# A change to a kernel

A Trainium2 kernel in Tile. Each change is traced through the code before it is run; then its result is given, and at the end why.

## The inputs

The reference program's inputs, by name, type and shape:

~~~text
x: float32 [3327, 256]
adj: float32 [3327, 3327]
L0_gnn_W: float32 [256, 256]
L0_gnn_b: float32 [256]
L0_ffn_Wg: float32 [8, 256]
L0_ffn_bg: float32 [8]
L0_ffn_W1: float32 [8, 1024, 256]
L0_ffn_b1: float32 [8, 1024]
L0_ffn_W2: float32 [8, 256, 1024]
L0_ffn_b2: float32 [8, 256]
L1_gnn_W_proj: float32 [256, 256]
L1_gnn_b_proj: float32 [256]
L1_gnn_W_gcn: float32 [256, 256]
L1_gnn_b_gcn: float32 [256]
L1_ffn_router_w: float32 [8, 256]
L1_ffn_w1: float32 [8, 256, 256]
L1_ffn_b1: float32 [8, 256]
L1_ffn_w2: float32 [8, 256, 256]
L1_ffn_b2: float32 [8, 256]
~~~

## The kernel

This version passes the check below. Parts that the changes do not touch are left out, as marked.

~~~python
from contextlib import ExitStack
import concourse.bass as bass
import concourse.tile as tile
from concourse import mybir
from concourse._compat import with_exitstack
from concourse.bass import ds, ts
from concourse.masks import make_identity
F32 = mybir.dt.float32
BF16 = mybir.dt.bfloat16
I32 = mybir.dt.int32
AF = mybir.ActivationFunctionType
ALU = mybir.AluOpType
AX = mybir.AxisListType
PSUM = bass.MemoryType.PSUM
SP = mybir.EngineType.SP
N = 3327
P = 128
NT = 26
NP = NT * P
D = 256
DC = D // P
E = 8
H = 1024
PW = 256
NPAN = NP // PW
# ... lines 26 to 31 stand in the diff
SB = 256
SG = SB // P
AWAY = 4 * SB
NB = (K * NP + E * (SB - 1)) // SB
WT, ID = D, D + 1
# ... lines 37 to 42 stand in the diff
def gnn_moe_two_layers(
    ctx: ExitStack,
    tc: tile.TileContext,
    x_in: bass.AP,
    adjT: bass.AP,
    adj: bass.AP,
    g0_w: bass.AP,
    g0_b: bass.AP,
    f0_wgT: bass.AP,
    f0_bg: bass.AP,
    f0_w1T: bass.AP,
    f0_b1: bass.AP,
    f0_w2T: bass.AP,
    f0_b2: bass.AP,
    g1_wp: bass.AP,
    g1_bp: bass.AP,
    g1_wg: bass.AP,
    g1_bg: bass.AP,
    f1_rT: bass.AP,
    f1_w1: bass.AP,
    f1_b1: bass.AP,
    f1_w2: bass.AP,
    f1_b2: bass.AP,
    out: bass.AP,
):
    nc = tc.nc
    const = ctx.enter_context(tc.tile_pool(name="const", bufs=1))
    state = ctx.enter_context(tc.tile_pool(name="state", bufs=1))
    work = ctx.enter_context(tc.tile_pool(name="work", bufs=3))
    dram = ctx.enter_context(tc.tile_pool(name="dram", bufs=1, space=bass.MemoryType.DRAM))
    psh = ctx.enter_context(tc.tile_pool(name="psh", bufs=2, space=PSUM))
# ... lines 74 to 79 stand in the diff
        nc.sync.dma_start(out=x[:, t : t + n, :], in_=x_in[:, t : t + n, :])
    ident = const.tile([P, P], F32, name="ident")
    make_identity(nc, ident)
    ones = const.tile([P, 1], F32, name="ones")
    nc.gpsimd.memset(ones, 1.0)
    ones_sq = const.tile([P, P], BF16, name="ones_sq")
    nc.gpsimd.memset(ones_sq, 1.0)
    before = const.tile([P, P], BF16, name="before")
    nc.gpsimd.memset(before, 1.0)
    nc.gpsimd.affine_select(
        out=before,
        in_=before,
        compare_op=ALU.is_gt,
        fill=0.0,
        base=0,
        pattern=[[1, P]],
        channel_multiplier=-1,
    )
    lower = const.tile([P, E, E], F32, name="lower")
    nc.gpsimd.memset(lower, 0.0)
    upto = const.tile([P, E, E], F32, name="upto")
# ... lines 101 to 104 left out
        nc.gpsimd.memset(upto[:, e, 0 : e + 1], 1.0)
    which = const.tile([P, K, E], F32, name="which")
    for k in range(K):
        nc.gpsimd.memset(which[:, k, :], float(k))
    def counting(name, n, step):
        i = const.tile([P, n], I32, name=name + "_i")
        nc.gpsimd.iota(i, pattern=[[step, n]], base=0, channel_multiplier=0)
        f = const.tile([P, n], F32, name=name)
        nc.vector.tensor_copy(f, i)
        return f
    starts = counting("starts", E, NP)
    blocks = counting("blocks", NB, 1)
    slots = counting("slots", NB, SB)
    rows = counting("rows", NP // SB, SB)
    ids_i = const.tile([P, NT, K], I32, name="ids_i")
# ... lines 120 to 133 stand in the diff
        for o in earlier:
            tc.add_manual_dep(later.ins, o.ins.name, after, reason="same rows of DRAM")
    def by_feature(name, w):
        t = const.tile([P, DC, w.shape[1]], F32, name=name)
        nc.gpsimd.dma_start(out=t, in_=w.rearrange("(c p) n -> p c n", p=P))
        return t
    def on_all_partitions(name, b):
        t = const.tile([P, b.shape[1]], F32, name=name)
        nc.gpsimd.dma_start(out=t, in_=b.partition_broadcast(P))
        return t
    def plain(name, a):
        t = const.tile(list(a.shape), F32, name=name)
        nc.gpsimd.dma_start(out=t, in_=a)
        return t
    g0_w_sb = by_feature("g0_w_sb", g0_w)
    g0_b_sb = on_all_partitions("g0_b_sb", g0_b[0:1, :])
    f0_wg_sb = by_feature("f0_wg_sb", f0_wgT)
    f0_bg_sb = on_all_partitions("f0_bg_sb", f0_bg[0:1, :])
    g1_wp_sb = by_feature("g1_wp_sb", g1_wp)
    g1_bp_sb = plain("g1_bp_sb", g1_bp)
    g1_wg_sb = by_feature("g1_wg_sb", g1_wg)
    g1_bg_sb = on_all_partitions("g1_bg_sb", g1_bg[0:1, :])
    f1_r_sb = by_feature("f1_r_sb", f1_rT)
    def statistics(t0, n):
        st = work.tile([P, n, 6], F32, name="ln_st")
        mv = work.tile([P, n, 2], F32, name="ln_mv")
        for g in range(n):
            nc.vector.bn_stats(out=st[:, g, :], in_=x[:, t0 + g, :])
            nc.vector.bn_aggr(out=mv[:, g, :], in_=st[:, g, :])
        ve = work.tile([P, n], F32, name="ln_ve")
        nc.vector.tensor_scalar(ve, mv[:, :, 1], EPS, None, ALU.add)
        half = work.tile([P, n], I32, name="ln_half")
        nc.vector.tensor_scalar(half, ve.bitcast(I32), 1, None, ALU.logical_shift_right)
        guess = work.tile([P, n], I32, name="ln_guess")
        nc.vector.tensor_scalar(guess, half, -1.0, float(0x5F3759DF), ALU.mult, ALU.add)
        rs = guess.bitcast(F32)
        nw = work.tile([P, n], F32, name="ln_nw")
        for _ in range(3):
            nc.vector.scalar_tensor_tensor(nw, rs, -0.5, rs, ALU.mult, ALU.mult)
            nc.vector.tensor_tensor(nw, nw, ve, ALU.mult)
            nc.vector.scalar_tensor_tensor(rs, nw, 1.5, rs, ALU.add, ALU.mult)
        return mv, rs
    def layernorm(t0, n, stats=None, at=0):
        mv, rs = stats or statistics(t0, n)
        xn = work.tile([P, n, K, RW], F32, name="xn")
        xnT = work.tile([P, DC, n * P], F32, name="xnT")
        pt = pst.tile([P, DC, n * P], F32, name="pt", tag="pt")
        for g in range(n):
            nc.vector.tensor_scalar(
                xn[:, g, 0, 0:D], x[:, t0 + g, :], mv[:, at + g, 0:1], rs[:, at + g : at + g + 1],
                ALU.subtract, ALU.mult,
            )
            for c in range(DC):
# ... lines 187 to 193 stand in the diff
                ps, lhsT=lhsT[:, c, :], rhs=w_sb[:, c, :], start=(c == 0), stop=(c == DC - 1)
            )
        nc.scalar.copy(s[:, i, :], ps)
    def add_relu(x_tile, ps, b_sb):
        t = work.tile([P, D], F32, name="gnn_t")
        nc.vector.tensor_tensor(t, ps, b_sb, ALU.add)
        nc.vector.scalar_tensor_tensor(x_tile, t, 0.0, x_tile, ALU.max, ALU.add)
# ... lines 201 to 219 stand in the diff
                    for c in range(CJ):
                        j = k * CJ + c
                        nc.tensor.matmul(
                            ps[it],
                            lhsT=chunks[k][:, c, ts(it, P)],
                            rhs=s[:, j, :],
                            start=(j == 0),
                            stop=(j == NT - 1),
                        )
            for it in range(PW // P):
                add_relu(x[:, pan * (PW // P) + it, :], ps[it], b_sb)
            after(pan)
    def rows_of(a, t0, n):
        return a[t0 * P : (t0 + n) * P, :].rearrange("(n p) d -> p n d", p=P)
    def logits(n, xnT, w_sb):
        pg = pst.tile([P, n, E], F32, name="pg", tag="pt")
        for g in range(n):
            for c in range(DC):
                nc.tensor.matmul(
                    pg[:, g, :],
                    lhsT=xnT[:, c, ts(g, P)],
                    rhs=w_sb[:, c, :],
                    start=(c == 0),
                    stop=(c == DC - 1),
                )
        return pg
    def top_two(sc, n):
        mine = sc.unsqueeze(3).to_broadcast([P, n, E, E])
        others = sc.unsqueeze(2).to_broadcast([P, n, E, E])
        gt = work.tile([P, n, E, E], F32, name="rt_gt")
        eq = work.tile([P, n, E, E], F32, name="rt_eq")
        nc.vector.tensor_tensor(gt, others, mine, ALU.is_gt)
        nc.vector.tensor_tensor(eq, others, mine, ALU.is_equal)
        nc.vector.tensor_tensor(
            eq, eq, lower.unsqueeze(1).to_broadcast([P, n, E, E]), ALU.mult
        )
        nc.vector.tensor_tensor(gt, gt, eq, ALU.add)
        rank = work.tile([P, n, E], F32, name="rt_rank")
        nc.vector.tensor_reduce(rank, gt, AX.X, ALU.add)
        both = work.tile([P, n, E], BF16, name="rt_both")
        nc.vector.tensor_scalar(both, rank, float(K), None, ALU.is_lt)
        sel = work.tile([P, n, K, E], F32, name="rt_sel")
        nc.vector.tensor_tensor(
            sel,
            rank.unsqueeze(2).to_broadcast([P, n, K, E]),
            which.unsqueeze(1).to_broadcast([P, n, K, E]),
            ALU.is_equal,
        )
        return sel, chosen(sel, sc, n), both
    def chosen(sel, values, n):
        m = work.tile([P, n, K, E], F32, name="rt_m")
        nc.vector.tensor_tensor(
            m, sel, values.unsqueeze(2).to_broadcast([P, n, K, E]), ALU.mult
# ... lines 273 to 276 left out
    def weights0(xn, xnT, n):
        pg = logits(n, xnT, f0_wg_sb)
        sc = work.tile([P, n, E], F32, name="rt_sc")
        nc.vector.tensor_tensor(
            sc, pg, f0_bg_sb.unsqueeze(1).to_broadcast([P, n, E]), ALU.add
        )
        sel, top, both = top_two(sc, n)
        d = work.tile([P, n], F32, name="rt_d")
        nc.vector.tensor_tensor(d, top[:, :, 1], top[:, :, 0], ALU.subtract)
        nc.scalar.activation(d, d, AF.Exp)
        w = xn[:, :, :, WT]
        nc.vector.tensor_scalar(w[:, :, 0], d, 1.0, None, ALU.add)
        nc.vector.reciprocal(w[:, :, 0], w[:, :, 0])
        nc.vector.tensor_tensor(w[:, :, 1], w[:, :, 0], d, ALU.mult)
        return sel, both
    def weights1(xn, xnT, n):
        pg = logits(n, xnT, f1_r_sb)
        m = work.tile([P, n], F32, name="rt_max")
        nc.vector.tensor_reduce(m, pg, AX.X, ALU.max)
        ex = work.tile([P, n, E], F32, name="rt_sc")
        nc.vector.tensor_tensor(
            ex, pg, m.unsqueeze(2).to_broadcast([P, n, E]), ALU.subtract
        )
        nc.scalar.activation(ex, ex, AF.Exp)
        sm = work.tile([P, n], F32, name="rt_sm")
        nc.vector.tensor_reduce(sm, ex, AX.X, ALU.add)
        nc.vector.reciprocal(sm, sm)
        nc.vector.tensor_tensor(ex, ex, sm.unsqueeze(2).to_broadcast([P, n, E]), ALU.mult)
        sel, top, both = top_two(ex, n)
        nc.vector.tensor_tensor(sm, top[:, :, 0], top[:, :, 1], ALU.add)
        nc.vector.tensor_scalar(sm, sm, 1e-12, None, ALU.max)
        nc.vector.reciprocal(sm, sm)
        nc.vector.tensor_tensor(
            xn[:, :, :, WT], top, sm.unsqueeze(2).to_broadcast([P, n, K]), ALU.mult
        )
        return sel, both
    def list_tokens(xn, sel, both, t0, n, xlist, group):
        nc.gpsimd.tensor_copy(xn[:, :, 1, 0:D], xn[:, :, 0, 0:D])
        nc.gpsimd.tensor_copy(xn[:, :, :, ID], ids[:, t0 : t0 + n, :])
        pr = pst.tile([P, n, E], F32, name="pr", tag="pt")
        for g in range(n):
            i = t0 + g
            nc.tensor.matmul(pr[:, g, :], lhsT=before, rhs=both[:, g, :], start=True, stop=False)
            nc.tensor.matmul(pr[:, g, :], lhsT=ones_sq, rhs=cum[:, i, :], start=False, stop=True)
            nc.vector.tensor_tensor(cum[:, i + 1, :], cum[:, i, :], both[:, g, :], ALU.add)
        row = work.tile([P, n, E], F32, name="rt_row")
        nc.vector.tensor_tensor(
            row, pr, starts.unsqueeze(1).to_broadcast([P, n, E]), ALU.add
        )
        idx = work.tile([P, n * K], I32, name="rt_idx")
        nc.vector.tensor_copy(idx, chosen(sel, row, n).rearrange("p n k -> p (n k)"))
# ... lines 328 to 336 stand in the diff
            out_offset=bass.IndirectOffsetOnAxis(ap=index, axis=0),
            in_=rows_,
            in_offset=None,
        )
# ... lines 341 to 353 stand in the diff
            rows.unsqueeze(1).to_broadcast([P, E, nr]),
            ALU.is_gt,
# ... lines 356 to 392 stand in the diff
        nc.vector.tensor_tensor(row, row, first, ALU.subtract)
# ... lines 394 to 447 stand in the diff
                for c in range(DC):
                    nc.tensor.transpose(pt[:, c, ts(g, P)], xb[:, g, ts(c, P)], ident)
            xT = pool.tile([P, DC, SB], F32, name="xT")
            nc.vector.tensor_copy(xT, pt)
            return xT
        def first(xT, w1, bb1):
            hT = pool.tile([P, hc_n, SB], F32, name="hT")
            for hc in range(hc_n):
                ps = psh.tile([P, SB], F32, name="ps_h", tag="ph")
                for c in range(DC):
                    nc.tensor.matmul(
                        ps,
                        lhsT=w1[:, c, ts(hc, P)],
                        rhs=xT[:, c, :],
                        start=(c == 0),
                        stop=(c == DC - 1),
# ... lines 464 to 475 stand in the diff
                    nc.tensor.matmul(
                        ps,
                        lhsT=hT[:, hc, ts(g, P)],
                        rhs=w2[:, hc, :],
                        start=(hc == 0),
                        stop=(hc == hc_n - 1),
                    )
                nc.vector.tensor_tensor(y[:, g, :], ps, bb2, ALU.add)
                nc.vector.tensor_scalar(
# ... lines 485 to 499 stand in the diff
            in_=ys[t0 * P * K : (t0 + n) * P * K, :].rearrange(
                "(n p k) d -> p n (k d)", p=P, k=K
            ),
        )
        follow(d, outputs)
        x_t = x[:, t0 : t0 + n, :]
        for k in range(K):
            nc.vector.tensor_tensor(x_t, x_t, yt[:, :, k * D : (k + 1) * D], ALU.add)
    xlist0 = dram.tile([E * NP, RW], F32, name="xlist0")
    xlist1 = dram.tile([E * NP, RW], F32, name="xlist1")
    ys0 = dram.tile([YROWS, D], F32, name="ys0")
# ... lines 511 to 618 stand in the diff
    with tc.For_i(0, NT, 1) as i:
        nc.sync.dma_start(out=f, in_=adj[ts(i, P), :])
        filtered(f)
        thr = pool.tile([P, 1], I32, name="thr")
        nc.vector.memset(thr, 0)
        cand = pool.tile([P, 1], I32, name="cand")
        cnt = pool.tile([P, 1], F32, name="cnt_k")
        enough = pool.tile([P, 1], I32, name="enough")
        for bit in range(29, -1, -1):
            nc.vector.tensor_scalar(cand, thr, 1 << bit, None, ALU.bitwise_or)
            nc.vector.tensor_scalar(
                junk, f, cand.bitcast(F32), None, ALU.is_ge, ALU.add, accum_out=cnt
            )
            nc.vector.tensor_scalar(enough, cnt, float(TOPK), None, ALU.is_ge)
# ... lines 633 to 637 left out
        nc.vector.tensor_scalar(junk, f, thr_f, None, ALU.is_gt, ALU.add, accum_out=cnt)
        nc.vector.tensor_scalar(room, cnt, -1.0, float(TOPK), ALU.mult, ALU.add)
        nc.vector.tensor_scalar(eq, f, thr_f, None, ALU.is_equal)
        lim = pool.tile([P, 1], F32, name="lim")
        nc.vector.memset(lim, 0.0)
        cand_l = pool.tile([P, 1], F32, name="cand_l")
        fits = pool.tile([P, 1], F32, name="fits")
        for bit in range(11, -1, -1):
            nc.vector.tensor_scalar(cand_l, lim, float(1 << bit), None, ALU.add)
            nc.vector.scalar_tensor_tensor(
                junk, iota, cand_l, eq, ALU.is_lt, ALU.mult, accum_out=cnt
            )
            nc.vector.tensor_tensor(fits, cnt, room, ALU.is_le)
            nc.vector.scalar_tensor_tensor(
                lim, fits, float(1 << bit), lim, ALU.mult, ALU.add
            )
# ... lines 654 to 660 stand in the diff
                nc.tensor.transpose(pt[:, g, :], f[:, ts(j + g, P)], ident)
            nc.scalar.copy(fT[:, j : j + 2, :], pt)
        ps = psy.tile([P, D], F32, name="ps_k", tag="py")
        for j in range(NT):
            nc.tensor.matmul(
                ps, lhsT=fT[:, j, :], rhs=s[:, j, :], start=(j == 0), stop=(j == NT - 1)
            )
        add_relu(x[:, ds(i, 1), :].rearrange("p a d -> p (a d)"), ps, b_sb)
def kernel(
    x,
    adj,
    L0_gnn_W,
    L0_gnn_b,
    L0_ffn_Wg,
# ... lines 675 to 688 left out
):
# ... lines 690 to 695 left out
    xp = np.zeros((NP, D), np.asarray(x).dtype)
    xp[:N] = x
    ap = np.zeros((NP, NP), np.asarray(adj).dtype)
    ap[:N, :N] = adj
    arrays = {
        "x": xp.reshape(NT, P, D).transpose(1, 0, 2),
        "adjT": ap.T.reshape(NCHUNK, CJ, P, NPAN, PW).transpose(3, 0, 2, 1, 4),
        "adj": ap,
        "g0_w": np.asarray(L0_gnn_W),
        "g0_b": np.asarray(L0_gnn_b).reshape(1, D),
        "f0_wgT": np.asarray(L0_ffn_Wg).T,
        "f0_bg": np.asarray(L0_ffn_bg).reshape(1, E),
        "f0_w1T": np.asarray(L0_ffn_W1).transpose(0, 2, 1),
        "f0_b1": columns(L0_ffn_b1, H // P),
        "f0_w2T": np.asarray(L0_ffn_W2).transpose(0, 2, 1),
        "f0_b2": np.asarray(L0_ffn_b2),
# ... lines 712 to 723 left out
    for name, a in arrays.items():
        a = np.ascontiguousarray(a)
        feeds[f"in_{name}"] = a
        args.append(
            nc.dram_tensor(
# ... lines 729 to 731 left out
    args.append(nc.dram_tensor("out_x", (NP, D), F32, kind="ExternalOutput").ap())
# ... lines 733 to 736 left out
~~~

## The check

Each version is built for the chip and then run in the instruction-level simulator with its race detector on. The run must end, and the outputs must be finite and agree with the reference within bounds. A version can fail by a data race, a semaphore race, a deadlock, NaN or inf, wrong values, a read of memory that it has not written, or a refusal by the build. The simulator fills memory that was never written with NaN and refuses most reads of bytes that still belong to an earlier tile. Tile gives a tile its slot at its first write; tiles of one tag take their slots in the order in which the code first writes them, while other ready work may be reordered; a deadlock over slots is found when the kernel is built.

## Change 1, to the kernel above

~~~diff
--- before.py
+++ after.py
@@ -26,6 +26,7 @@
 NCHUNK = 2
 CJ = NT // NCHUNK
 RING = 6
+PIECE = CJ * PW
 TOPK = 700
 EPS = 1e-5
 K = 2
@@ -37,6 +38,10 @@
 RW = D + 2
 SPARE = K * NP
 YROWS = SPARE + NB * SB + E * SB
+EARLY_PAN = NPAN - 2
+EARLY = 8
+LATE = NB - EARLY
+assert K * EARLY_PAN * PW >= E * (SB - 1) + EARLY * SB
 PAIRS = [(t, 2) for t in range(0, NT, 2)]
 FOURS = [(0, 2)] + [(t, 4) for t in range(2, NT, 4)]
 @with_exitstack
@@ -74,6 +79,8 @@
     psy = ctx.enter_context(tc.tile_pool(name="psy", bufs=4, space=PSUM))
     pst = ctx.enter_context(tc.tile_pool(name="pst", bufs=2, space=PSUM))
     x = state.tile([P, NT, D], F32, name="x")
+    s = state.tile([P, NT, D], F32, name="s")
+    ring = [state.tile([P, PIECE], F32, name=f"ring{i}") for i in range(RING)]
     cum = state.tile([P, NT + 1, E], BF16, name="cum")
     for t in range(0, NT, 4):
         n = min(4, NT - t)
@@ -120,14 +127,16 @@
     nc.gpsimd.iota(ids_i, pattern=[[K * P, NT], [1, K]], base=0, channel_multiplier=K)
     ids = const.tile([P, NT, K], F32, name="ids")
     nc.vector.tensor_copy(ids, ids_i)
-    spare_i = const.tile([P, NB, SG], I32, name="spare_i")
-    nc.gpsimd.iota(spare_i, pattern=[[SB, NB], [P, SG]], base=SPARE, channel_multiplier=1)
-    spare = const.tile([P, NB, SG], F32, name="spare")
+    spare_i = const.tile([P, LATE, SG], I32, name="spare_i")
+    nc.gpsimd.iota(spare_i, pattern=[[SB, LATE], [P, SG]], base=SPARE, channel_multiplier=1)
+    spare = const.tile([P, LATE, SG], F32, name="spare")
     nc.vector.tensor_copy(spare, spare_i)
     slot_i = const.tile([P, SG], I32, name="slot_i")
     nc.gpsimd.iota(slot_i, pattern=[[P, SG]], base=-AWAY, channel_multiplier=1)
     slot = const.tile([P, SG], F32, name="slot")
     nc.vector.tensor_copy(slot, slot_i)
+    early_table = const.tile([P, 2, EARLY], I32, name="early_table")
+    done = const.tile([P, E], F32, name="done")
     rows_written, outputs = [], []
     after = mybir.DependencyInfo(mybir.DependencyClass.Sync, mybir.DependencyReason.DATA)
     def follow(later, earlier):
@@ -187,7 +196,7 @@
                 nc.tensor.transpose(pt[:, c, ts(g, P)], xn[:, g, 0, ts(c, P)], ident)
         nc.scalar.copy(xnT, pt)
         return xn, xnT
-    def node_features(i, lhsT, w_sb, s):
+    def node_features(i, lhsT, w_sb):
         ps = psy.tile([P, D], F32, name="ps_s", tag="py")
         for c in range(DC):
             nc.tensor.matmul(
@@ -201,19 +210,19 @@
     def filtered(a):
         nc.vector.scalar_tensor_tensor(a, a, 0.0, a, ALU.max, ALU.mult)
         nc.scalar.activation(a, a, AF.Tanh)
-    def chunk_ring(pool):
-        return [pool.tile([P, CJ, PW], F32, name=f"adj_chunk{i}") for i in range(RING)]
-    def load_panel(ring, pan, prepare):
+    def piece(pan, k):
+        return ring[(pan * NCHUNK + k) % RING].rearrange("p (c w) -> p c w", w=PW)
+    def load_panel(pan, prepare):
         for k in range(NCHUNK):
-            a = ring[(pan * NCHUNK + k) % RING]
+            a = piece(pan, k)
             nc.sync.dma_start(out=a, in_=adjT[pan, k])
             prepare(pan, k, a)
-    def aggregate(ring, s, b_sb, prepare, after, loaded=0):
+    def aggregate(b_sb, prepare, after, loaded=0):
         for pan in range(NPAN):
             while loaded < min(pan + RING // NCHUNK, NPAN):
-                load_panel(ring, loaded, prepare)
+                load_panel(loaded, prepare)
                 loaded += 1
-            chunks = [ring[(pan * NCHUNK + k) % RING] for k in range(NCHUNK)]
+            chunks = [piece(pan, k) for k in range(NCHUNK)]
             ps = [psy.tile([P, D], F32, name="ps_g", tag="py") for _ in range(PW // P)]
             for k in range(NCHUNK):
                 for it in range(PW // P):
@@ -328,9 +337,9 @@
         for g in range(n):
             for k in range(K):
                 q = g * K + k
-                rows_written.append(
-                    scatter(xlist, idx[:, q : q + 1], xn[:, g, k, :], "rows" + group)
-                )
+                d = scatter(xlist, idx[:, q : q + 1], xn[:, g, k, :], "rows" + group)
+                tc.declare_no_dep(d.ins, group="early" + group, reason="not rows of full blocks")
+                rows_written.append(d)
     def scatter(a, index, rows_, group):
         d = nc.gpsimd.indirect_dma_start(
             out=a[:, :],
@@ -341,13 +350,15 @@
         tc.declare_no_dep(d.ins, group=group, reason="all have rows of their own")
         tc.add_to_no_dep_group(group, d.ins)
         return d
-    def plan():
+    def steps(routed, early):
         pc = pst.tile([P, E], F32, name="pc", tag="pt")
-        nc.tensor.matmul(pc, lhsT=ones_sq, rhs=cum[:, NT, :], start=True, stop=True)
+        nc.tensor.matmul(pc, lhsT=ones_sq, rhs=cum[:, routed, :], start=True, stop=True)
         cnt = work.tile([P, E], F32, name="pl_cnt", bufs=1)
         nc.vector.tensor_copy(cnt, pc)
         nr = rows.shape[1]
         more = work.tile([P, E, nr], F32, name="pl_more", bufs=1)
+        if early:
+            nc.vector.tensor_scalar(cnt, cnt, float(1 - SB), None, ALU.add)
         nc.vector.tensor_tensor(
             more,
             cnt.unsqueeze(2).to_broadcast([P, E, nr]),
@@ -356,37 +367,68 @@
         )
         nb = work.tile([P, E], F32, name="pl_nb", bufs=1)
         nc.vector.tensor_reduce(nb, more, AX.X, ALU.add)
+        if not early:
+            nc.vector.tensor_tensor(nb, nb, done, ALU.subtract)
         ee = work.tile([P, E, E], F32, name="pl_ee", bufs=1)
         nc.vector.tensor_tensor(ee, upto, nb.unsqueeze(1).to_broadcast([P, E, E]), ALU.mult)
         end = work.tile([P, E], F32, name="pl_end", bufs=1)
         nc.vector.tensor_reduce(end, ee, AX.X, ALU.add)
-        past = work.tile([P, NB, E], F32, name="pl_past", bufs=1)
+        n = EARLY if early else LATE
+        past = work.tile([P, n, E], F32, name="pl_past", bufs=1)
         nc.vector.tensor_tensor(
             past,
-            end.unsqueeze(1).to_broadcast([P, NB, E]),
-            blocks.unsqueeze(2).to_broadcast([P, NB, E]),
+            end.unsqueeze(1).to_broadcast([P, n, E]),
+            blocks[:, 0:n].unsqueeze(2).to_broadcast([P, n, E]),
             ALU.is_le,
         )
+        return cnt, nb, end, past
+    def sums_before(past, v, n, m):
+        tmp = work.tile([P, n, m, E], F32, name="pl_tmp", bufs=1)
+        nc.vector.tensor_tensor(
+            tmp,
+            past.unsqueeze(2).to_broadcast([P, n, m, E]),
+            v.unsqueeze(1).to_broadcast([P, n, m, E]),
+            ALU.mult,
+        )
+        sums = work.tile([P, n, m], F32, name="pl_sums", bufs=1)
+        nc.vector.tensor_reduce(sums, tmp, AX.X, ALU.add)
+        return sums
+    def plan_early():
+        cnt, nb, end, past = steps(EARLY_PAN * PW // P, True)
+        v = work.tile([P, 2, E], F32, name="pl_v", bufs=1)
+        nc.vector.memset(v, 1.0)
+        nc.vector.tensor_scalar(v[:, 1, :], nb, float(SB), None, ALU.mult)
+        sums = sums_before(past, v, EARLY, 2)
+        row = work.tile([P, EARLY], F32, name="pl_row", bufs=1)
+        nc.vector.tensor_tensor(row, slots[:, 0:EARLY], sums[:, :, 1], ALU.subtract)
+        nc.vector.tensor_copy(early_table[:, 0, :], sums[:, :, 0])
+        nc.vector.scalar_tensor_tensor(
+            early_table[:, 1, :], sums[:, :, 0], float(NP), row, ALU.mult, ALU.add
+        )
+        nc.vector.tensor_tensor(done, nb, end, ALU.subtract)
+        nc.vector.tensor_scalar(done, done, float(EARLY), 0.0, ALU.add, ALU.max)
+        nc.vector.tensor_tensor(done, done, nb, ALU.min)
+    def plan():
+        cnt, nb, end, past = steps(NT, False)
         last = work.tile([P, E], F32, name="pl_last", bufs=1)
         nc.vector.tensor_scalar(last, cnt, float(-SB), 0.0, ALU.add, ALU.max)
         v = work.tile([P, 3, E], F32, name="pl_v", bufs=1)
         nc.vector.memset(v, 1.0)
-        nc.vector.tensor_scalar(v[:, 1, :], nb, float(SB), None, ALU.mult)
+        lead = v[:, 1, 0 : E - 1]
+        nc.vector.tensor_tensor(lead, nb[:, 0 : E - 1], done[:, 1:E], ALU.subtract)
+        nc.vector.tensor_tensor(lead, lead, done[:, 0 : E - 1], ALU.add)
+        nc.vector.tensor_scalar(lead, lead, float(SB), None, ALU.mult)
         nc.vector.tensor_tensor(
             v[:, 2, 0 : E - 1], last[:, 1:E], last[:, 0 : E - 1], ALU.subtract
         )
-        tmp = work.tile([P, NB, 3, E], F32, name="pl_tmp", bufs=1)
-        nc.vector.tensor_tensor(
-            tmp,
-            past.unsqueeze(2).to_broadcast([P, NB, 3, E]),
-            v.unsqueeze(1).to_broadcast([P, NB, 3, E]),
-            ALU.mult,
-        )
-        sums = work.tile([P, NB, 3], F32, name="pl_sums", bufs=1)
-        nc.vector.tensor_reduce(sums, tmp, AX.X, ALU.add)
-        row = work.tile([P, NB], F32, name="pl_row", bufs=1)
-        nc.vector.tensor_tensor(row, slots, sums[:, :, 1], ALU.subtract)
-        first = work.tile([P, NB], F32, name="pl_first", bufs=1)
+        sums = sums_before(past, v, LATE, 3)
+        row = work.tile([P, LATE], F32, name="pl_row", bufs=1)
+        done_rows = work.tile([P, 1], F32, name="pl_done_rows", bufs=1)
+        nc.vector.tensor_scalar(done_rows, done[:, 0:1], float(SB), None, ALU.mult)
+        nc.vector.scalar_tensor_tensor(
+            row, slots[:, 0:LATE], done_rows, sums[:, :, 1], ALU.add, ALU.subtract
+        )
+        first = work.tile([P, LATE], F32, name="pl_first", bufs=1)
         nc.vector.scalar_tensor_tensor(
             first, sums[:, :, 2], last[:, 0:1], row, ALU.add, ALU.min
         )
@@ -394,54 +436,76 @@
         nc.vector.scalar_tensor_tensor(
             first, sums[:, :, 0], float(NP), first, ALU.mult, ALU.add
         )
-        used = work.tile([P, NB], F32, name="pl_used", bufs=1)
+        used = work.tile([P, LATE], F32, name="pl_used", bufs=1)
         nc.vector.tensor_scalar(used, sums[:, :, 0], float(E), None, ALU.is_lt)
-        table = work.tile([P, 2, NB], I32, name="pl_table", bufs=1)
+        table = work.tile([P, 2, LATE], I32, name="pl_table", bufs=1)
         nc.vector.tensor_tensor(table[:, 0, :], sums[:, :, 0], used, ALU.mult)
         nc.vector.tensor_tensor(table[:, 1, :], first, used, ALU.mult)
         nc.vector.scalar_tensor_tensor(row, used, float(-AWAY), row, ALU.mult, ALU.add)
-        own = work.tile([P, NB, SG], F32, name="pl_own", bufs=1)
+        own = work.tile([P, LATE, SG], F32, name="pl_own", bufs=1)
         nc.vector.tensor_tensor(
             own,
-            slot.unsqueeze(1).to_broadcast([P, NB, SG]),
-            row.unsqueeze(2).to_broadcast([P, NB, SG]),
+            slot.unsqueeze(1).to_broadcast([P, LATE, SG]),
+            row.unsqueeze(2).to_broadcast([P, LATE, SG]),
             ALU.is_ge,
         )
-        aside = work.tile([P, NB, SG], F32, name="pl_aside", bufs=1)
+        aside = work.tile([P, LATE, SG], F32, name="pl_aside", bufs=1)
         nc.vector.tensor_tensor(aside, spare, own, ALU.mult)
         nc.vector.tensor_tensor(aside, spare, aside, ALU.subtract)
         return table, own, aside
-    def experts(pool, wpool, xlist, ys, group, blocks, n_hidden, func, w1T, b1, w2T, b2):
+    def experts(pool, xlist, ys, group, n_hidden, func, w1T, b1, w2T, b2):
         hc_n = n_hidden // P
-        table, own, aside = blocks
-        def load(t):
+        parts = [("w1", DC * n_hidden), ("xb", SG * RW), ("b1", hc_n), ("w2", hc_n * D), ("b2", D)]
+        places = 1 + sum(n for _, n in parts) // PIECE
+        where = {}
+        at = 0
+        for name, n in parts:
+            if at // PIECE != (at + n - 1) // PIECE:
+                at = (at // PIECE + 1) * PIECE
+            where[name] = (at // PIECE, at % PIECE, n)
+            at += n
+        assert at <= places * PIECE and RING % places == 0
+        free = EARLY_PAN - 1
+        loaded = []
+        def load(late):
+            t = len(loaded)
+            table = late[0] if t >= EARLY else early_table
+            col = t - EARLY if t >= EARLY else t
+            base = free * NCHUNK + t * places
+            def view(name):
+                q, at, n = where[name]
+                return ring[(base + q) % RING][:, at : at + n]
             row = nc.values_load(
-                table[0:1, 1, t : t + 1], engines=[SP], min_val=0, max_val=E * NP - SB
-            )
-            e = nc.values_load(table[0:1, 0, t : t + 1], engines=[SP], min_val=0, max_val=E - 1)
-            xb = pool.tile([P, SG, RW], F32, name="xb", bufs=4)
+                table[0:1, 1, col : col + 1], engines=[SP], min_val=0, max_val=E * NP - SB
+            )
+            e = nc.values_load(
+                table[0:1, 0, col : col + 1], engines=[SP], min_val=0, max_val=E - 1
+            )
+            xb = view("xb").rearrange("p (g d) -> p g d", g=SG)
             d = nc.sync.dma_start(
                 out=xb, in_=xlist[ds(row, SB), :].rearrange("(g p) d -> p g d", p=P)
             )
             follow(d, rows_written)
-            w1 = wpool.tile([P, DC, n_hidden], F32, name="w1")
+            if t < EARLY:
+                tc.add_to_no_dep_group("early" + group, d.ins)
+            w1 = view("w1").rearrange("p (c h) -> p c h", c=DC)
             nc.sync.dma_start(
                 out=w1, in_=w1T[ds(e, 1), :, :].rearrange("o (c p) h -> p (o c) h", p=P)
             )
-            bb1 = wpool.tile([P, hc_n], F32, name="bb1")
+            bb1 = view("b1")
             nc.sync.dma_start(
                 out=bb1, in_=b1[:, ds(e, 1), :].rearrange("p o h -> p (o h)")
             )
-            w2 = wpool.tile([P, hc_n, D], F32, name="w2")
+            w2 = view("w2").rearrange("p (c d) -> p c d", d=D)
             nc.sync.dma_start(
                 out=w2, in_=w2T[ds(e, 1), :, :].rearrange("o (c p) d -> p (o c) d", p=P)
             )
-            bb2 = wpool.tile([P, D], F32, name="bb2")
+            bb2 = view("b2")
             nc.sync.dma_start(
                 out=bb2,
                 in_=b2[ds(e, 1), :].to_broadcast([P, D]),
             )
-            return xb, w1, bb1, w2, bb2
+            loaded.append((xb, w1, bb1, w2, bb2))
         def turned(xb):
             pt = pst.tile([P, DC, SB], F32, name="ptb", tag="pt")
             for g in range(SG):
@@ -464,12 +528,17 @@
                     )
                 nc.scalar.activation(hT[:, hc, :], ps, func, bias=bb1[:, hc : hc + 1])
             return hT
-        def second(t, xb, hT, w2, bb2):
-            index_f = pool.tile([P, SG], F32, name="index_f")
-            nc.vector.tensor_tensor(index_f, xb[:, :, ID], own[:, t, :], ALU.mult)
-            index = pool.tile([P, SG], I32, name="index")
-            nc.vector.tensor_tensor(index, index_f, aside[:, t, :], ALU.add)
-            y = pool.tile([P, SG, D], F32, name="y")
+        def second(t, late, hT):
+            xb, _, _, w2, bb2 = loaded[t]
+            index = pool.tile([P, SG], I32, name="index", bufs=3)
+            if t < EARLY:
+                nc.vector.tensor_copy(index, xb[:, :, ID])
+            else:
+                _, own, aside = late
+                index_f = pool.tile([P, SG], F32, name="index_f")
+                nc.vector.tensor_tensor(index_f, xb[:, :, ID], own[:, t - EARLY, :], ALU.mult)
+                nc.vector.tensor_tensor(index, index_f, aside[:, t - EARLY, :], ALU.add)
+            y = pool.tile([P, SG, D], F32, name="y", bufs=3)
             for g in range(SG):
                 ps = psy.tile([P, D], F32, name="ps_y", tag="py")
                 for hc in range(hc_n):
@@ -485,15 +554,19 @@
                     y[:, g, :], y[:, g, :], xb[:, g, WT : WT + 1], None, ALU.mult
                 )
                 outputs.append(scatter(ys, index[:, g : g + 1], y[:, g, :], "outputs" + group))
-        pending = None
-        for t in range(NB):
-            xb, w1, bb1, w2, bb2 = load(t)
-            hT = first(turned(xb), w1, bb1)
-            if pending is not None:
-                second(*pending)
-            pending = (t, xb, hT, w2, bb2)
-        second(*pending)
-        rows_written.clear()
+        def rest(late):
+            pending = None
+            for t in range(NB):
+                while len(loaded) < min(t + RING // places, NB):
+                    load(late)
+                xb, w1, bb1, _, _ = loaded[t]
+                hT = first(turned(xb), w1, bb1)
+                if pending is not None:
+                    second(*pending)
+                pending = (t, late, hT)
+            second(*pending)
+            rows_written.clear()
+        return load, rest
     def add_outputs(yt, ys, t0, n):
         d = nc.sync.dma_start(
             out=yt,
@@ -511,108 +584,114 @@
     ys1 = dram.tile([YROWS, D], F32, name="ys1")
     most = const.tile([1, NPAN], F32, name="most")
     nc.gpsimd.memset(cum[:, 0, :], 0.0)
+    p0 = ctx.enter_context(tc.tile_pool(name="blk", bufs=2))
     for e in range(E):
-        zeros = work.tile([P, SG, RW], F32, name="zeros", bufs=2)
+        zeros = p0.tile([P, H // P, SB], F32, name="hT").rearrange("p h b -> p (h b)")
+        zeros = zeros[:, 0 : SG * RW].rearrange("p (g d) -> p g d", g=SG)
         nc.gpsimd.memset(zeros, 0.0)
         nc.gpsimd.tensor_scalar(
             zeros[:, :, ID], slot, float(AWAY + SPARE + (NB + e) * SB), None, ALU.add
         )
         for xlist in (xlist0, xlist1):
-            nc.scalar.dma_start(
+            nc.sync.dma_start(
                 out=xlist[e * NP : e * NP + SB, :].rearrange("(g p) d -> p g d", p=P), in_=zeros
             )
-    with tc.tile_pool(name="gnn0", bufs=1) as g0, tc.tile_pool(name="adj0", bufs=1) as a0:
-        s0 = g0.tile([P, NT, D], F32, name="s0")
-        for t, n in PAIRS:
-            _, xnT = layernorm(t, n)
-            for g in range(n):
-                node_features(t + g, xnT[:, :, ts(g, P)], g0_w_sb, s0)
-        cnt = {}
-        def count(pan, k, a):
-            if k == 0:
-                cnt[pan] = work.tile([P, PW], F32, name="cnt")
-                nc.vector.tensor_scalar(cnt[pan], a[:, 0, :], 0.0, None, ALU.is_gt)
-            for c in range(1 if k == 0 else 0, CJ):
-                nc.vector.scalar_tensor_tensor(
-                    cnt[pan], a[:, c, :], 0.0, cnt[pan], ALU.is_gt, ALU.add
-                )
-        def after0(pan):
-            pc = pst.tile([1, PW], F32, name="pcr", tag="pt")
-            nc.tensor.matmul(pc, lhsT=ones, rhs=cnt[pan], start=True, stop=True)
-            nc.vector.tensor_reduce(most[0:1, pan : pan + 1], pc, AX.X, ALU.max)
-            t, n = PAIRS[pan]
-            xn, xnT = layernorm(t, n)
-            sel, both = weights0(xn, xnT, n)
-            list_tokens(xn, sel, both, t, n, xlist0, "0")
-        aggregate(chunk_ring(a0), s0, g0_b_sb, count, after0)
+    for t, n in PAIRS:
+        _, xnT = layernorm(t, n)
+        for g in range(n):
+            node_features(t + g, xnT[:, :, ts(g, P)], g0_w_sb)
+    cnt = {}
+    def count(pan, k, a):
+        if k == 0:
+            cnt[pan] = work.tile([P, PW], BF16, name="cnt", bufs=2)
+            nc.vector.tensor_scalar(cnt[pan], a[:, 0, :], 0.0, None, ALU.is_gt)
+        for c in range(1 if k == 0 else 0, CJ):
+            nc.vector.scalar_tensor_tensor(
+                cnt[pan], a[:, c, :], 0.0, cnt[pan], ALU.is_gt, ALU.add
+            )
+    load0, rest0 = experts(
+        p0, xlist0, ys0, "0", H, AF.Relu, f0_w1T, f0_b1, f0_w2T, f0_b2
+    )
+    def after0(pan):
+        if pan == EARLY_PAN:
+            load0(None)
+            load0(None)
+        pc = pst.tile([1, PW], F32, name="pcr", tag="pt")
+        nc.tensor.matmul(pc, lhsT=ones_sq[:, 0:1], rhs=cnt[pan], start=True, stop=True)
+        nc.vector.tensor_reduce(most[0:1, pan : pan + 1], pc, AX.X, ALU.max)
+        t, n = PAIRS[pan]
+        xn, xnT = layernorm(t, n)
+        sel, both = weights0(xn, xnT, n)
+        list_tokens(xn, sel, both, t, n, xlist0, "0")
+        if pan == EARLY_PAN - 1:
+            plan_early()
+    aggregate(g0_b_sb, count, after0)
     most_all = const.tile([1, 1], F32, name="most_all")
     nc.vector.tensor_reduce(most_all, most, AX.X, ALU.max)
     most_int = const.tile([1, 1], I32, name="most_int")
     nc.vector.tensor_copy(most_int, most_all)
-    with tc.tile_pool(name="blk0", bufs=3) as p0, tc.tile_pool(name="w0", bufs=3) as w0:
-        experts(
-            p0, w0, xlist0, ys0, "0", plan(), H, AF.Relu, f0_w1T, f0_b1, f0_w2T, f0_b2
-        )
-    with tc.tile_pool(name="gnn1", bufs=1) as g1, tc.tile_pool(name="adj1", bufs=1) as a1:
-        s1 = g1.tile([P, NT, D], F32, name="s1")
-        ring1 = chunk_ring(a1)
-        ahead = RING // NCHUNK - 1
-        for i, (t0, n0) in enumerate(FOURS):
-            free = ring1[RING - 1 - i % NCHUNK].rearrange("p c w -> p (c w)")
-            add_outputs(
-                free[:, 0 : n0 * K * D].rearrange("p (n d) -> p n d", n=n0), ys0, t0, n0
-            )
-            stats = statistics(t0, n0)
-            for at in range(0, n0, 2):
-                t, n = t0 + at, 2
-                _, xnT = layernorm(t, n, stats, at)
-                h2T = work.tile([P, DC, n * P], F32, name="h2T")
-                for oc in range(DC):
-                    ps = psh.tile([P, n * P], F32, name="ps_p", tag="ph")
-                    for c in range(DC):
-                        nc.tensor.matmul(
-                            ps,
-                            lhsT=g1_wp_sb[:, c, ts(oc, P)],
-                            rhs=xnT[:, c, :],
-                            start=(c == 0),
-                            stop=(c == DC - 1),
-                        )
-                    nc.scalar.activation(
-                        h2T[:, oc, :], ps, AF.Tanh, bias=g1_bp_sb[:, oc : oc + 1]
+    rest0(plan())
+    ahead = RING // NCHUNK - 1
+    for i, (t0, n0) in enumerate(FOURS):
+        yt = ring[RING - 1 - i % NCHUNK][:, 0 : n0 * K * D].rearrange("p (n d) -> p n d", n=n0)
+        add_outputs(yt, ys0, t0, n0)
+        stats = statistics(t0, n0)
+        for at in range(0, n0, 2):
+            t, n = t0 + at, 2
+            _, xnT = layernorm(t, n, stats, at)
+            h2T = work.tile([P, DC, n * P], F32, name="h2T")
+            for oc in range(DC):
+                ps = psh.tile([P, n * P], F32, name="ps_p", tag="ph")
+                for c in range(DC):
+                    nc.tensor.matmul(
+                        ps,
+                        lhsT=g1_wp_sb[:, c, ts(oc, P)],
+                        rhs=xnT[:, c, :],
+                        start=(c == 0),
+                        stop=(c == DC - 1),
                     )
-                for g in range(n):
-                    node_features(t + g, h2T[:, :, ts(g, P)], g1_wg_sb, s1)
-        def filter_chunk(pan, k, a):
-            filtered(a)
-        outputs.clear()
-        for pan in range(ahead):
-            load_panel(ring1, pan, filter_chunk)
-        def after1(pan):
-            t, n = PAIRS[pan]
-            xn, xnT = layernorm(t, n)
-            sel, both = weights1(xn, xnT, n)
-            list_tokens(xn, sel, both, t, n, xlist1, "1")
-            x_t = x[:, t : t + n, :]
-            nc.gpsimd.tensor_tensor(x_t, x_t, xn[:, :, 0, 0:D], ALU.add)
-        most_reg = nc.values_load(most_int[0:1, 0:1], min_val=0, max_val=NP)
-        with tc.If(most_reg > TOPK) as many:
-            with tc.tile_pool(name="topk", bufs=1) as tk:
-                topk_rows(tc, tk, ring1, psy, pst, adj, s1, x, g1_bg_sb, ident, filtered, add_relu)
-            for pan in range(NPAN):
-                after1(pan)
-        with many.Else():
-            aggregate(ring1, s1, g1_bg_sb, filter_chunk, after1, loaded=ahead)
-    with tc.tile_pool(name="blk1", bufs=3) as p1, tc.tile_pool(name="w1", bufs=4) as w1:
-        experts(
-            p1, w1, xlist1, ys1, "1", plan(), D, AF.Gelu, f1_w1, f1_b1, f1_w2, f1_b2
-        )
-    with tc.tile_pool(name="y1", bufs=3) as y1:
-        for t, n in FOURS:
-            add_outputs(y1.tile([P, n, K * D], F32, name="yt"), ys1, t, n)
-            nc.scalar.dma_start(out=rows_of(out, t, n), in_=x[:, t : t + n, :])
+                nc.scalar.activation(
+                    h2T[:, oc, :], ps, AF.Tanh, bias=g1_bp_sb[:, oc : oc + 1]
+                )
+            for g in range(n):
+                node_features(t + g, h2T[:, :, ts(g, P)], g1_wg_sb)
+    def filter_chunk(pan, k, a):
+        filtered(a)
+    outputs.clear()
+    for pan in range(ahead):
+        load_panel(pan, filter_chunk)
+    def after1(pan):
+        t, n = PAIRS[pan]
+        xn, xnT = layernorm(t, n)
+        sel, both = weights1(xn, xnT, n)
+        list_tokens(xn, sel, both, t, n, xlist1, "1")
+        x_t = x[:, t : t + n, :]
+        nc.gpsimd.tensor_tensor(x_t, x_t, xn[:, :, 0, 0:D], ALU.add)
+        if pan == EARLY_PAN - 1:
+            plan_early()
+    def after1_but_last(pan):
+        if pan < NPAN - 1:
+            after1(pan)
+    most_reg = nc.values_load(most_int[0:1, 0:1], min_val=0, max_val=NP)
+    with tc.If(most_reg > TOPK) as many:
+        with tc.tile_pool(name="topk", bufs=1) as tk:
+            topk_rows(tc, tk, ring, psy, pst, adj, s, x, g1_bg_sb, ident, filtered, add_relu)
+        for pan in range(NPAN):
+            after1_but_last(pan)
+    with many.Else():
+        aggregate(g1_bg_sb, filter_chunk, after1_but_last, loaded=ahead)
+    load1, rest1 = experts(p0, xlist1, ys1, "1", D, AF.Gelu, f1_w1, f1_b1, f1_w2, f1_b2)
+    for _ in range(EARLY // 2):
+        load1(None)
+    after1(NPAN - 1)
+    rest1(plan())
+    for i, (t, n) in enumerate(FOURS):
+        yt = ring[i % RING][:, 0 : n * K * D].rearrange("p (n d) -> p n d", n=n)
+        add_outputs(yt, ys1, t, n)
+        nc.scalar.dma_start(out=rows_of(out, t, n), in_=x[:, t : t + n, :])
 def topk_rows(tc, pool, places, psy, pst, adj, s, x, b_sb, ident, filtered, add_relu):
     nc = tc.nc
-    f, junk, eq, iota = (a.rearrange("p c w -> p (c w)") for a in places[:4])
+    f, junk, eq, iota = places[:4]
     iota_i = junk.bitcast(I32)
     nc.gpsimd.iota(iota_i, pattern=[[1, NP]], base=0, channel_multiplier=0)
     nc.vector.tensor_copy(iota, iota_i)
@@ -654,7 +733,7 @@
         nc.vector.scalar_tensor_tensor(eq, iota, lim, eq, ALU.is_lt, ALU.mult)
         nc.vector.scalar_tensor_tensor(eq, f, thr_f, eq, ALU.is_gt, ALU.add)
         nc.vector.tensor_tensor(f, f, eq, ALU.mult)
-        fT = places[1].rearrange("p c (g q) -> p (c g) q", q=P)
+        fT = places[1].rearrange("p (g q) -> p g q", q=P)
         for j in range(0, NT, 2):
             pt = pst.tile([P, 2, P], F32, name="ptk", tag="pt")
             for g in range(2):
~~~

### Trace

1. Hunks in order.
   - Constants: `PIECE`, `EARLY_PAN`, `EARLY`, `LATE`.
   - `s` and six `ring` tiles move into the `state` pool.
   - `spare` shrinks to LATE columns; `early_table` and `done` are new constants.
   - `piece`, `load_panel` and `aggregate` work on the shared ring, `node_features` on the shared `s`.
   - `list_tokens` gives each scatter a no-dep group, "early" + group.
   - `plan` splits into `steps`, `sums_before`, `plan_early` and `plan`.
   - `experts` keeps weights and rows in ring pieces and returns `load` and `rest`.
   - `second` takes the index straight from the ID column for early blocks; `y` and `index` get three slots.
   - Driver: one `blk` pool, `zeros` inside tag `hT`, zero DMAs on sync, `cnt` BF16 with two slots, early loads, last `after1` outside the If, outputs through the ring.
   - `topk_rows` takes flat ring places.

2. Constants: NP = 3328, NPAN = 13, CJ = 13, PIECE = 3328 floats (13312 bytes). NB = (6656 + 2040) // 256 = 33, EARLY_PAN = 11, EARLY = 8, LATE = 25. The assert holds: 5632 >= 4088.

3. Does the space fit? Bytes per partition, rounded up to 32:
   - const: about 12032.
   - state: 26624 + 26624 + 79872 + 448 = 133568.
   - work, three slots: about 11168 × 3 = 33504.
   - plan tiles: about 5504; `cnt`: 1024.
   - blk: `hT` 16384, `xT` 4096, `y` 6144, indices 160, together 26784.

   The total is 212416, and the small topk tiles add about 256. 208 KiB is 212992. The Trainium skill's SBUF page gives about 208 KiB usable on trn2, so this fits narrowly. Some tiles are in lines left out, so a small risk stays.

4. `cnt` with two slots: at pan 0, panels 0, 1 and 2 are all loaded before `after0(0)` in the code. `cnt[2]` waits for the matmul that reads `cnt[0]`. Does that matmul need `cnt[2]`? It needs only `cnt[0]` and a `pt` slot, so it is ready work that can go ahead. `cnt[3]` likewise waits on `after0(1)`. No cycle. Values reach at most 26, exact in BF16, and both matmul operands are BF16.

5. `plan_early` runs after `after0(10)`, with `cum[:, 22, :]` written. `cnt - 255 > 256*j` counts full blocks; there are at least (5632 - 2040)/256, so 14, and eight early blocks exist. `done = min(max(nb - end + 8, 0), nb)` is each expert's share of them.

6. `plan`: `lead` sums over passed experts to `nb` minus `done[e]` plus `done[0]`. With `done_rows` added, row = SB × (t - passed blocks + done[e]), as needed. For an unused column `row - first >= 0`, since `first` is a min with `row`; `slot` is at most -769, so `own` is 0 and the index is spare. This closes.

7. Early loads: `load0` at pan 11 follows the scatters of panels 0 to 10, held by `follow(d, rows_written)`. Later scatters write rows at or above the counts that `plan_early` used, so rows of full blocks do not change. `zeros` writes only the part of its tile that its DMA reads. These close.

8. Layout of `experts` for layer 0: w1 2048, xb 516, b1 8 lie in place 0 (0 to 2571). w2 would cross 3328, so it moves to place 1 with b2. The parts sum to 4876, so `places` = 2. `base = 20 + 2*t`: block 0 takes pieces 2 and 3, block 1 pieces 4 and 5, block 2 pieces 0 and 1, block 3 is 26 % 6, pieces 2 and 3 again. Panel 10 held 2 and 3, panel 11 held 4 and 5; both are consumed when `load0` is called. That entry is sound.

9. Now the loop in `rest`: `while len(loaded) < min(t + RING // places, NB): load(late)`, then `first(...)`, then `second(*pending)`.
   - t = 0: the bound is 3, block 2 is loaded, `first` runs on block 0, pending = 0.
   - t = 1: the bound is 4, so `load` writes block 3 into pieces 2 and 3. Then `first` runs on block 1, and only then comes `second(0)`.

   Does `second(0)` still read block 0? It takes `xb, _, _, w2, bb2 = loaded[t]`, views of pieces 2 and 3. They are fixed state tiles, not rotating slots. Tile orders accesses as the code writes them, so the load of block 3 comes first and `second(0)` waits for it. It therefore reads block 3's IDs, weights, w2 and b2 with block 0's `hT`. The ring is three blocks deep, yet the pending block needs its place while three newer ones are held.

10. Middle trip, t = 15: the bound 18 loads block 17 into block 14's place, and `second(14)` reads block 17. End: at t = 30 the bound is 33, block 32 is loaded, and `second(29)` reads block 32. From t = 31 nothing is loaded, so `second(30)` to `second(32)` read their own. Layer 1 has `places` = 1 and the same fault at distance six: t = 1 loads block 6 into piece 2, block 0's.

11. What reaches `ys0`? `index` for t < 8 is `xb[:, :, ID]`, now the IDs of blocks 3 to 10. No trip reads the IDs of blocks 0, 1 or 2 under their own number. An unused trailing block has its table entry multiplied by 0, so it loads rows 0 to 255 of expert 0; a late `second` may rewrite block 0's IDs from those. The rows of blocks 1 and 2, generally full early blocks, are still not scattered. No printed line fills `ys0` beforehand.

12. `add_outputs` reads every token row: `ys[t0 * P * K : (t0 + n) * P * K, :]`. The unwritten rows hold NaN in the simulator, and `add_outputs` reads them.

13. Could a race come first? With about 30 used blocks, `second(27)` to `second(29)` may all hold the IDs of expert 0's first rows, and their scatters are in one no-dep group. That depends on the routed counts and on how the detector treats indirect rows, so it is possible but not certain.

14. Remaining places: the output loop uses `ring[i % RING]` with n ≤ 4, 2048 floats of 3328, in bounds. `topk_rows` takes the flat tiles; `fT` is 26 × 128 = 3328. These close.

15. Ranking: the refill before `second` is certain on every schedule. It gives wrong products and leaves token rows of `ys0` unwritten; those are read as NaN when layer 0's outputs are added. A data race on duplicate rows is the next candidate, then plain wrong values. The forecast is a failure with NaN on the way.

Verdict before the run: it produces NaN or inf (chance of passing: 4 in 100).

### Result

The version failed with a data race.

~~~text
RaceCondition: Single-core race (core 0)
WRITE(ys0_175) without proper synchronization with prior op WRITE(ys0_175) that updates DMASW7_49 to 144, but this WRITE only waited on DMASW7_49 >= 128. Both are SDMA packets (numbered per (queue, engine) ring, over the whole run, in the order their producers registered them): prior is packet #71 on SWDGE queue 0 (qPoolDynamic) engine 2; current is packet #73 on SWDGE queue 0 (qPoolDynamic) engine 0: different SDMA engines of one queue, and nothing but a waited semaphore orders packets across engines. Remedy: wait the earlier DMA's semaphore before issuing the later one, or keep every packet  [cut]
Prior Instruction I-3863 :  PL DMACopy wait:S[DVE_49]>=1220 out=[dt.float32@ys0_175_set:[[256, 17152], [1, 256]]] in=[dt.float32@y_3849_set:[[512, 128], [1, 256]], dt.int32@index_3847_set:[[2, 128], [1, 1]], R[Pool_last_index_3861]] queue=qPoolDynamic mode=Copy oob_is_err=True cce_op=AluOpType.bypass single_packet=False ant_dge_precooked=False  update:S[DMASW7_49]+=16
Current Instruction I-3959 :  PL DMACopy wait:S[DVE_49]>=1227 out=[dt.float32@ys0_175_set:[[256, 17152], [1, 256]]] in=[dt.float32@y_3945_set:[[512, 128], [1, 256]], dt.int32@index_3943_set:[[2, 128], [1, 1]], R[Pool_last_index_3957]] queue=qPoolDynamic mode=Copy oob_is_err=True cce_op=AluOpType.bypass single_packet=False ant_dge_precooked=False  update:S[DMASW1_49]+=16
~~~

## Trying a fix

Step 9 found it. I-3863 (`y_3849_set`, `index_3847_set`) and I-3959 (`y_3945_set`, `index_3943_set`) are `ys0` scatters, likely of neighbouring `second` calls below EARLY, using refilled late blocks' raw IDs, which overlap where `first` is clamped. The refill bound must count the pending block. The remedy is cut.

~~~diff
--- before.py
+++ after.py
@@ -558,5 +558,5 @@
             pending = None
             for t in range(NB):
-                while len(loaded) < min(t + RING // places, NB):
+                while len(loaded) < min(t - 1 + RING // places, NB):
                     load(late)
                 xb, w1, bb1, _, _ = loaded[t]
~~~

At trip t the highest block loaded is t - 2 + RING // places, whose place belonged to block t - 2, already past `second`. Layer 0 keeps three blocks including the pending one, layer 1 six, and block t is always present. Early IDs are then those of full blocks, and late ones pass through `own` and `aside`. No space is added. A fault in layer 1 or the narrow no-dep groups could still be hidden, but their arithmetic closes; a pass is likely. Chance of passing: 88 in 100.

The patched version was refused by the build.

~~~text
NotImplementedError: out of registers and spilling not implemented
Failure during register allocation:
No available registers for SP_tmp_5922
Allocatable registers: 54
  Neighbor SP_tmp_5920 is using register Some(61)
  Neighbor SP_tmp_load_most_int_3189_6967 is using register Some(22)
  Neighbor SP_tmp_load_pl_table_3228_5329 is using register Some(50)
  Neighbor SP_tmp_load_pl_table_3228_4153 is using register Some(28)
  Neighbor SP_tmp_load_pl_table_3228_5025 is using register Some(45)
  Neighbor SP_tmp_load_pl_table_3228_5221 is using register Some(47)
  Neighbor SP_tmp_load_pl_table_3228_5515 is using register Some(53)
  Neighbor SP_tmp_load_pl_table_3228_4339 is using register Some(31)
  Neighbor SP_tmp_load_early_table_153_3575 is using register Some(17)
  Neighbor SP_tmp_load_pl_table_3228_3949 is using register Some(23)
  ... and 44 more neighbors
[cut]
~~~

### A second try, on top of the first

The run got no further than the build, so the refill bound is neither confirmed nor refuted. The new message is register pressure on SP: `SP_tmp_5922` finds none of 54 registers, and its neighbours hold `load_early_table`, many `load_pl_table` values and `load_most_int`. Each `load` makes two values, `row` and `e`, and they need only the table. Its DMAs need a free ring place, now later. The values can therefore be fetched for many blocks ahead: LATE = 25 blocks alone make 50, and early values, `most_int` and address temporaries come on top. The neighbour list is cut, so the full tally is likely rather than shown. A repair has to bound how far the fetches run ahead. Queueing each block's two fetches behind the previous block's last DMA on SP does this in both layers, without restoring the overwrite.

~~~diff
--- before.py
+++ after.py
@@ -468,4 +468,5 @@
         free = EARLY_PAN - 1
         loaded = []
+        queued = []
         def load(late):
             t = len(loaded)
@@ -476,10 +477,13 @@
                 q, at, n = where[name]
                 return ring[(base + q) % RING][:, at : at + n]
-            row = nc.values_load(
-                table[0:1, 1, col : col + 1], engines=[SP], min_val=0, max_val=E * NP - SB
-            )
-            e = nc.values_load(
-                table[0:1, 0, col : col + 1], engines=[SP], min_val=0, max_val=E - 1
-            )
+            with ExitStack() as order:
+                if queued:
+                    order.enter_context(tc.issue_after(queued[-1].ins))
+                row = nc.values_load(
+                    table[0:1, 1, col : col + 1], engines=[SP], min_val=0, max_val=E * NP - SB
+                )
+                e = nc.values_load(
+                    table[0:1, 0, col : col + 1], engines=[SP], min_val=0, max_val=E - 1
+                )
             xb = view("xb").rearrange("p (g d) -> p g d", g=SG)
             d = nc.sync.dma_start(
@@ -502,8 +506,9 @@
             )
             bb2 = view("b2")
-            nc.sync.dma_start(
+            d_b2 = nc.sync.dma_start(
                 out=bb2,
                 in_=b2[ds(e, 1), :].to_broadcast([P, D]),
             )
+            queued.append(d_b2)
             loaded.append((xb, w1, bb1, w2, bb2))
         def turned(xb):
~~~

Only a few blocks' `row` and `e` can now be live on SP, since the fetches for one block are issued after the `b2` DMA of the block before. The edges follow program order and here close no cycle, and `queued` is empty at each layer's first load. No space is added. The risks are that `issue_after` wants another form of the instruction, that address temporaries still crowd SP, or that a later fault was hidden by the build error. Chance of passing: 73 in 100.

The patched version passed the check.

The pass confirms the two patches together, and the patched version was not run on a chip. The bound cures the overwrite. The `issue_after` hunk adds order on SP, where each block's two table fetches are now issued behind the previous block's `b2` DMA, so fetching far ahead is given up. Early loads and the ring stay. That hunk was not run without the bound, and the number of live registers was never printed.

## Why change 1 failed

The deciding rule comes from the code: `ring` pieces are fixed tiles, so a read after a refill sees the new bytes. Before the change `xb` and the weights were rotating tiles of a pool, and a slot was reused after the last use of its tile, the delayed `second` included.

The second fault has a rule of its own: a value loaded from a table holds a register until its last use, and the build does not spill. Data dependencies alone do not keep such a load near the DMA that uses it.

A chip would be harmed by the overwrite too: `ys0` receives wrong rows and some are never written. The Trainium skill's DMA page also says that nothing orders DMAs across the 16 engines.

The trace in hindsight. Steps 9 and 10 found the cause; steps 13 and 15 misjudged how it shows. Step 11 wrote rightly that `index` holds "the IDs of blocks 3 to 10" but did not ask whether the late ones among them, blocks 8 to 10, repeat rows.

Step 13 looked for duplicates at `second(27)` to `second(29)`, with "about 30 used blocks" never derived, and called the race merely possible. Step 15 then put the NaN first, although the `add_outputs` of step 12 comes after the layer 0 scatters, so a duplicate among them is met sooner. The run stopped at the race, so it does not show whether NaN would have followed. The patched version scatters each block under its own IDs.

No step counted the registers of SP. The failing version did build, so this limit came to light with the later refill.

To carry over. When rotating tiles are replaced by a hand-indexed ring with a delayed second stage, check each refill against the last reader. If the stale data are scatter indices in a no-dep group, ask first whether two scatters then name the same row. When a refill moves later, ask also what may run ahead of it and how many registers that holds.
